# A change to a kernel

A Trainium2 kernel in raw Bass. Each change is traced through the code before it is run; then its result is given, and at the end why.

## The inputs

From the reference program:

~~~python
kernel_name = 'mk_gnn_ffn_d1_gnn_r8_54cc2d'
~~~

The reference program's inputs, by name, type and shape:

~~~text
x: float32 [12500, 256]
src: int32 [212500]
dst: int32 [212500]
edge_weight: float32 [212500]
L0_gnn_W: float32 [256, 256]
L0_gnn_b: float32 [256]
L0_ffn_gate_w: float32 [256, 8]
L0_ffn_gate_b: float32 [8]
L0_ffn_W1: float32 [8, 256, 512]
L0_ffn_b1: float32 [8, 512]
L0_ffn_W2: float32 [8, 512, 256]
L0_ffn_b2: float32 [8, 256]
~~~

## The kernel

This version passes the check below. Parts that the changes do not touch are left out, as marked.

~~~python
from contextlib import ExitStack
from dataclasses import dataclass, field
import concourse.bass as bass
from concourse import mybir
F32 = mybir.dt.float32
I32 = mybir.dt.int32
ALU = mybir.AluOpType
ACT = mybir.ActivationFunctionType
AX = mybir.AxisListType
P = 128
N, D = 12500, 256
E_EDGES = 212500
NX, H = 8, 512
KD = D // P
KH = H // P
EPS = 1e-5
CG = 8
GROUP = CG * P
NG = -(-E_EDGES // GROUP)
assert NG % 2 == 0
NCH = NG * CG
W = 80
WG = 64
MAX_WINDOWS = NG + N // WG + 1
R = 3
NT = -(-N // P)
LAST = N - (NT - 1) * P
NPAD = NT * P
RING = 16
# ... lines 30 to 51 stand in the diff
LBLOCKS = [(b, min(LB, LJ - b)) for b in range(0, LJ, LB)]
# ... lines 53 to 62 stand in the diff
        g += 1
    return g
@dataclass
class Turn:
# ... lines 67 to 73 left out
    choose: int = -1
    place: int = -1
    refill: int = -1
# ... lines 77 to 89 stand in the diff
        if with_sums:
            t.gather = tau if tau < NG else -1
            t.sums = tau - 1 if 0 <= tau - 1 < NG else -1
            t.add = tau - 2 if 0 <= tau - 2 < NG else -1
        busy = with_sums and tau < NG
# ... lines 95 to 110 left out
        for k in range(NK):
            end = PARTS[k][1] - 1
# ... lines 113 to 121 left out
        for _ in range(2 if busy else 4):
# ... lines 123 to 128 left out
        waiting = open_to - item_next
        n_steps = (1 + (waiting > 6 and tau % 2 == 0)) if busy else 3
        for _ in range(n_steps):
# ... lines 132 to 136 left out
            if any(i >= 0 for i in step):
                t.steps.append(step)
            seq = [*seq[1:], entering]
        if turns and 0 <= turns[-1].linear < NT - XB:
# ... lines 141 to 149 stand in the diff
    return sum(t.linear >= 0 for t in PLAN[:g + 2])
for _g in range(NG):
    assert PER_GROUP * _g + BAND + W <= (RING + freed_before(_g)) * P
for _turn in PLAN:
    if _turn.linear >= 0:
        assert group_of_tile(_turn.linear) <= PLAN.index(_turn) - 2
# ... lines 156 to 161 stand in the diff
    with ExitStack() as s:
        sb = lambda name, shape, dt=F32: s.enter_context(nc.sbuf_tensor(name, shape, dt))
        ring = lambda name, n, shape, dt=F32: [sb(f"{name}{i}", shape, dt) for i in range(n)]
        sem = lambda name: s.enter_context(nc.semaphore(name))
        sems = lambda name, n: [sem(f"{name}{i}") for i in range(n)]
        B_SUM, B_TURN, B_XI, B_H, B_HT, B_Y, B_NODE, B_GATE = [
            s.enter_context(nc.psum_tensor(f"bank{i}", [P, 512], F32)) for i in range(8)]
        acc = sb("acc", [P, KD, RCOLS + W])
        w1, w2 = sb("w1", [P, NX, KD, H]), sb("w2", [P, NX, KH, D])
        b1T, b2B = sb("b1T", [P, NX * KH]), sb("b2B", [P, NX, D])
        gnn_wT, gnn_bB = sb("gnn_wT", [P, KD, D]), sb("gnn_bB", [P, D])
# ... lines 173 to 183 stand in the diff
        in_win, sums_n = sb("in_win", [P, CG]), sb("sums_n", [W, D])
        pre_rows = [a[:, 2 * i:2 * i + 2].rearrange("p e k n -> p (e k n)").rearrange("p (j f) -> p j f", f=D) for a in (w1, w2) for i in range(NX // 2)]
        pre_bn, pre_mv = ring("pre_bn", 2, [P, LB, 6]), ring("pre_mv", 2, [P, LB, 2])
        pre_std, pre_rstd, pre_shift = (sb(n, [P, LBUF, LB]) for n in ("pre_std", "pre_rstd", "pre_shift"))
        eps = sb("eps", [P, 1])
        x_t = ring("x_t", XB, [P, D])
# ... lines 190 to 192 left out
        xs = sb("xs", [P, XR, XW])
        xs_i = xs[:].bitcast(I32)
        xnT = sb("xnT", [P, KD, P])
        prob, prob2, mask1, mask2, cand, both, pos = (sb(n, [P, NTM, NX]) for n in ("prob", "prob2", "mask1", "mask2", "cand", "both", "pos"))
        count_et, upto_et = sb("count_et", [P, NX * NTM]), sb("upto_et", [P, NX * NTM])
        keep_et = {n: sb(f"keep_et{n}", [P, NX * n]) for n in sorted(set(SIZES))}
# ... lines 199 to 215 stand in the diff
        set_zero, set_iota, set_rest, dve_set, flag_set, pre_step = sem("set_zero"), sem("set_iota"), sem("set_rest"), sem("dve_set"), sem("flag_set"), sem("pre_step")
        pre_in, pre_out = sems("pre_in", LBUF), sems("pre_out", LBUF)
        pre_stats, pre_aggr, pre_root, pre_inv, pre_coef, pre_norm = (
            sem("pre_stats"), sem("pre_aggr"), sem("pre_root"), sem("pre_inv"), sem("pre_coef"), sem("pre_norm"))
        rows_in, spread_ready = sems("rows_in", R), sem("spread_ready")
        summed, sums_n_ready, sums_turned, added, zeroed, folded = (
            sem("summed"), sem("sums_n_ready"), sem("sums_turned"), sem("added"), sem("zeroed"), sem("folded"))
        x_in, x_biased, lin_summed, x1_ready, x1_out = sems("x_in", XB), sem("x_biased"), sem("lin_summed"), sem("x1_ready"), sems("x1_out", XB)
        ln_stats, ln_aggr, ln_root, coef_ready, xn_ready = sem("ln_stats"), sem("ln_aggr"), sem("ln_root"), sem("coef_ready"), sem("xn_ready")
        xn_turned, xnT_ready, logits_done = sem("xn_turned"), sem("xnT_ready"), sem("logits_done")
# ... lines 226 to 234 stand in the diff
        block = s.enter_context(nc.Block())
        in_idx = [xs_i[:, q, 0:CG] for q in range(2)]
        def tile(t):
            return acc[:, :, t % RING * P:(t % RING + 1) * P]
        def valid_rows(t):
            return LAST if t == NT - 1 else P
# ... lines 241 to 248 left out
        def wait_sent(eng, k):
            eng.wait_ge(sent[k], 32 * SIZES[k])
        def part_of_item(i):
            return min(k for k in range(NK) if i < sure_items(k))
        def slot_runs(k):
            t0, t1 = PARTS[k]
            cut = min(t1, (t0 // XR + 1) * XR)
            return [(t0, cut - t0)] + ([(cut, t1 - cut)] if cut < t1 else [])
        @block.gpsimd
        def _(pool):
# ... lines 259 to 265 stand in the diff
                    pool.indirect_dma_start(rows[q][:, c, :], None, xhat,
                                            bass.IndirectOffsetOnAxis(ap=src_t[:, g * CG + c:g * CG + c + 1], axis=0)).then_inc(rows_in[q], 16)
            pool.wait_ge(set_zero, 1)
            pool.affine_select(out=ident[:], in_=ident[:], compare_op=ALU.not_equal, fill=1.0, base=0,
                               pattern=[[-1, P]], channel_multiplier=1)
# ... lines 271 to 278 stand in the diff
                           allow_small_or_imprecise_dtypes=True).then_inc(set_rest, 1)
            pool.wait_ge(src_in, 16)
            for q in range(LBUF):
# ... lines 282 to 284 left out
            def send(t):
                k, n = PART_OF[t], valid_rows(t)
                pool.wait_ge(routed, k + 1)
# ... lines 288 to 303 stand in the diff
                        if t.gather >= R:
                            pool.wait_ge(summed, t.gather - R + 1)
                        gather(t.gather, t.gather % R)
# ... lines 307 to 314 stand in the diff
                        pool.wait_ge(idx_ready, v * 2 + q - 1)
                        pool.sem_inc(rows_begun, 1)
                        for c in range(CG):
                            pool.indirect_dma_start(
                                rows[q][:, c, :], None, xhat,
                                bass.IndirectOffsetOnAxis(ap=in_idx[q][:, c:c + 1], axis=0)).then_inc(rows_in[q], 16)
            either(pool, turns, general)
        @block.sync
        def _(sp):
            def load_rows(b):
# ... lines 325 to 328 left out
                if b == NLB - 1:
                    sp.dma_start(pre_rows[q][0:LREST, n, :], x[P * LJ:N]).then_inc(pre_in[q], 16)
            def store_rows(b):
# ... lines 332 to 334 left out
                if b == NLB - 1:
                    sp.dma_start(xhat[P * LJ:N], pre_rows[q][0:LREST, n, :]).then_inc(pre_out[q], 16)
            for b in range(4):
                load_rows(b)
# ... lines 339 to 345 stand in the diff
                load_rows(b)
            for to, a in ((gnn_wT[:], gnn_wT_in), (gnn_bB[:], gnn_b.partition_broadcast(P))):
                sp.dma_start(to, a).then_inc(node_params, 16)
            for to, a in ((gate_wS[:], gate_w), (gate_bB[:], gate_b.partition_broadcast(P))):
                sp.dma_start(to, a).then_inc(gate_params, 16)
            def load_x(t):
                n = valid_rows(t)
                if t >= XB:
                    sp.wait_ge(xn_ready, t - XB + 1)
                    sp.wait_ge(x1_out[t % XB], 16 * (t // XB))
                sp.dma_start(x_t[t % XB][0:n, :], x[t * P:t * P + n, :]).then_inc(x_in[t % XB], 16)
            for b in range(NLB):
                store_rows(b)
                if b + LBUF - 2 >= LBUF and b + LBUF - 2 < NLB:
                    load_rows(b + LBUF - 2)
# ... lines 361 to 375 stand in the diff
            def load_xi(i):
                k = part_of_item(i)
# ... lines 378 to 389 stand in the diff
                sp.dma_start(tile(t), sums_d[:, :, t * P:(t + 1) * P]).then_inc(refilled[t % 4], 16)
            def turns(plan, fast):
                for t in plan:
                    if t.refill >= 0:
                        refill(t.refill)
                    if t.load_x >= 0:
                        load_x(t.load_x)
# ... lines 397 to 409 stand in the diff
                cols, size = KD * (RCOLS + W), KD * (NPAD + WG)
                n = 0
# ... lines 412 to 417 left out
                with sp.Fori(0, NG // 2) as v:
                    for q in range(2):
# ... lines 420 to 422 left out
                        base = sp.value_load(base_i[:, bass.ds(g, 1)], min_val=0, max_val=N - 1)
                        with sp.Fori(w0, w_end) as w:
                            at = nc.s_assert_within(base + (w - w0) * WG, 0, NPAD,
                                                    skip_runtime_bounds_check_because="the window holds a node below N")
                            here = sums_d[:, :, bass.ds(at, WG)]
                            sp.wait_ge(win_stored, w * 16 + 16)
                            sp.dma_start(win_sums, here).then_inc(win_loaded, 16)
                            sp.wait_ge(win_added, w + 1)
                            sp.dma_start(here, win_sums).then_inc(win_stored, 16)
# ... lines 432 to 435 left out
        def _(pe):
            pe.wait_ge(set_rest, 1)
            pe.wait_ge(dve_set, 1)
# ... lines 439 to 445 left out
            def sums(g):
                q = g % R
                pe.wait_ge(rows_in[q], 16 * CG * (g // R + 1))
                pe.wait_ge(spread_ready, g + 1)
                if g:
                    pe.wait_ge(sums_n_ready, g)
                for c in range(CG):
                    done = nc.tensor.matmul(B_SUM[0:W, 0:D], spread[g % 2][:, c, :], rows[q][:, c, :],
                                            start=c == 0, stop=c == CG - 1)
                done.then_inc(summed, 1)
# ... lines 456 to 494 left out
            def turn_xi(i):
                pe.wait_ge(xi_in[i % XI], 16 * (i // XI + 1))
                if i:
                    pe.wait_ge(xiT_ready, i)
                for b in range(KD):
                    done = nc.tensor.transpose(B_XI[:, b * P:(b + 1) * P], xi[i % XI][:, b * P:(b + 1) * P], ident[:])
                done.then_inc(xi_turned, 1)
            def up(i):
                if i == 0:
                    pe.wait_ge(w_in, 16 * 2 * NX)
                pe.wait_ge(listed, part_of_item(i) + 1)
                e = pe.value_load(item_e[:, i:i + 1], min_val=0, max_val=NX - 1)
                pe.wait_ge(xiT_ready, i + 1)
                if i:
                    pe.wait_ge(h_ready, i)
# ... lines 510 to 512 left out
                done.then_inc(h_summed, 1)
            def turn_h(i):
                pe.wait_ge(h_ready, i + 1)
                if i:
                    pe.wait_ge(hT_ready, i)
                for j in range(KH):
                    done = nc.tensor.transpose(B_HT[:, j * P:(j + 1) * P], h_sb[i % 2][:, j * P:(j + 1) * P], ident[:])
                done.then_inc(h_turned, 1)
            def down(i):
                e = pe.value_load(item_e[:, i:i + 1], min_val=0, max_val=NX - 1)
                pe.wait_ge(hT_ready, i + 1)
                if i:
                    pe.wait_ge(y_ready, i)
# ... lines 526 to 528 left out
                done.then_inc(y_summed, 1)
# ... lines 530 to 539 left out
            def turns(plan, fast):
                for t in plan:
                    for a, b, _, _ in t.steps[:1]:
# ... lines 543 to 550 stand in the diff
                        linear(t.linear, fast)
                    for a, _, c, _ in t.steps[:1]:
                        step_down(a, c)
                    if t.gate >= 0:
# ... lines 555 to 560 stand in the diff
            def general():
                with pe.Fori(0, NG // 2) as v:
                    for q in range(2):
                        w0 = pe.value_load(win_start[:, bass.ds(v * 2 + q, 1)], min_val=0, max_val=MAX_WINDOWS)
                        w_end = pe.value_load(win_start[:, bass.ds(v * 2 + q + 1, 1)], min_val=1, max_val=MAX_WINDOWS)
                        with pe.Fori(w0, w_end) as w:
                            pe.wait_ge(rows_in[q], v * (16 * CG) + 16 * CG)
# ... lines 568 to 575 left out
        def _(act):
# ... lines 577 to 586 left out
            act.wait_ge(dve_set, 1)
# ... lines 588 to 600 left out
            act.dma_start(b2B[:].rearrange("p e f -> p (e f)"), b2.rearrange("e f -> (e f)").partition_broadcast(P)).then_inc(b2_in, 16)
            act.dma_start(b1T[:], b1_in).then_inc(b1_in_sem, 16)
            def copy_sums(g):
# ... lines 604 to 606 left out
                nc.scalar.activation(sums_n[:], B_SUM[0:W, 0:D], ACT.Copy).then_inc(sums_n_ready, 1)
            def normalise(t):
                if t >= XR:
                    wait_sent(act, PART_OF[t - XR])
                act.wait_ge(coef_ready, t + 1)
                nc.scalar.activation(xs[:, t % XR, 0:D], x_t[t % XB][:], ACT.Identity,
                                     bias=shift[t % XB][:], scale=rstd[t % XB][:]).then_inc(xn_ready, 1)
            def copy_xnT(t):
# ... lines 615 to 617 left out
                nc.scalar.activation(xnT[:].rearrange("p k n -> p (k n)"), B_GATE[:, D:2 * D], ACT.Copy).then_inc(xnT_ready, 1)
            def exponent(k):
                act.wait_ge(exp_ready, k + 1)
                nc.scalar.activation(prob[:, 0:SIZES[k], :], prob[:, 0:SIZES[k], :], ACT.Exp).then_inc(exp_done, 1)
            def copy_xiT(i):
                act.wait_ge(xi_turned, i + 1)
                if i >= 2:
                    act.wait_ge(h_summed, i - 1)
                nc.scalar.activation(xiT[i % 2][:].rearrange("p k n -> p (k n)"), B_XI[:, 0:D], ACT.Copy).then_inc(xiT_ready, 1)
            def copy_h(i):
                act.wait_ge(h_summed, i + 1)
                if i >= 2:
                    act.wait_ge(h_turned, i - 1)
                nc.scalar.activation(h_sb[i % 2][:], B_H[:], ACT.Copy).then_inc(h_ready, 1)
            def gelu(i):
                if i == 0:
                    act.wait_ge(b1_in_sem, 16)
                act.wait_ge(listed, part_of_item(i) + 1)
                e = act.value_load(item_e[:, i:i + 1], min_val=0, max_val=NX - 1)
                act.wait_ge(h_turned, i + 1)
                if i >= 2:
                    act.wait_ge(y_summed, i - 1)
# ... lines 640 to 642 left out
                done.then_inc(hT_ready, 1)
# ... lines 644 to 648 left out
            def turns(plan, fast):
# ... lines 650 to 667 left out
            def general():
                with act.Fori(1, NG // 2) as v:
                    for q in range(2):
                        act.wait_ge(win_group, v * 2 + q - 1)
                        nc.scalar.activation(in_idx[q], src_t[:, bass.ds((v * 2 + q) * CG, CG)], ACT.Copy).then_inc(idx_ready, 1)
            either(act, turns, general)
# ... lines 674 to 682 stand in the diff
                nc.vector.memset(keep_et[n][:], 1.0)
            nc.vector.memset(blank[:], 0.0).then_inc(dve_set, 1)
            pre = [0]
            def first_then(instruction):
                instruction.then_inc(pre_step, 1)
                pre[0] += 1
                dve.wait_ge(pre_step, pre[0])
            dve.wait_ge(base_in, 16)
            dve.wait_ge(last_in, 16)
            dve.wait_ge(set_iota, 1)
            first_then(nc.vector.tensor_copy(base_f[:], base_i[:]))
# ... lines 694 to 722 stand in the diff
                q, (_, n) = b % LBUF, LBLOCKS[b]
                some = [(P, j) for j in range(n)] + ([(LREST, n)] if b == NLB - 1 else [])
# ... lines 725 to 734 left out
            def coefficients(b):
# ... lines 736 to 741 left out
                nc.vector.scalar_tensor_tensor(pre_shift[:, q, :], pre_mv[b % 2][:, :, 0], -1.0, pre_rstd[:, q, :],
                                               op0=ALU.mult, op1=ALU.mult).then_inc(pre_coef, 1)
# ... lines 744 to 755 left out
            def add_group(g, n_clear):
                at = dve.value_load(base_m[:, g:g + 1], min_val=0, max_val=RCOLS - 1)
                here = acc[:, :, bass.ds(at, W)]
# ... lines 759 to 763 left out
                nc.vector.tensor_tensor(here, here, B_TURN[:, 0:KD * W].rearrange("p (k w) -> p k w", k=KD),
                                        op=ALU.add).then_inc(added, 1)
            def fold(m, n_added):
                dve.wait_ge(added, n_added)
                nc.vector.tensor_tensor(acc[:, :, 0:W], acc[:, :, 0:W], acc[:, :, RCOLS:], op=ALU.add).then_inc(folded, 1)
                dve.wait_ge(folded, m)
                nc.vector.memset(acc[:, :, RCOLS:], 0.0)
            def add_x(t):
# ... lines 772 to 774 left out
                dve.wait_ge(x_in[b], 16 * (t // XB + 1))
                nc.vector.tensor_tensor(x_t[b][:], x_t[b][:], gnn_bB[:], op=ALU.add).then_inc(x_biased, 1)
            def node(t, fast):
# ... lines 778 to 780 left out
                nc.vector.tensor_tensor(x_t[b][:], x_t[b][:], B_NODE[:, 0:D], op=ALU.add).then_inc(x1_ready, 1)
# ... lines 782 to 784 left out
                nc.vector.bn_stats(bn6[:], x_t[b][:]).then_inc(ln_stats, 1)
# ... lines 786 to 796 left out
                nc.vector.scalar_tensor_tensor(shift[b][:], mv2[:, 0:1], -1.0, rstd[b][:], op0=ALU.mult, op1=ALU.mult).then_inc(coef_ready, 1)
            steps = [0]
            def then(instruction):
                instruction.then_inc(route_step, 1)
                steps[0] += 1
                dve.wait_ge(route_step, steps[0])
            def per_tile(a, n):
                return a[:, 0:n].unsqueeze(2).to_broadcast([P, n, NX])
            def per_expert(a, n):
                return a[:].unsqueeze(1).to_broadcast([P, n, NX])
            def softmax(k):
                n, t1 = SIZES[k], PARTS[k][1]
                pr = prob[:, 0:n, :]
                dve.wait_ge(logits_done, t1)
# ... lines 811 to 813 left out
                nc.vector.tensor_tensor(pr, pr, per_tile(top, n), op=ALU.subtract).then_inc(exp_ready, 1)
            def choose(k):
                n, t1 = SIZES[k], PARTS[k][1]
# ... lines 817 to 829 left out
                if t1 == NT:
                    for mk in (m1, m2):
                        then(nc.vector.tensor_scalar(mk[:, n - 1, :], mk[:, n - 1, :], valid[:], None, op0=ALU.mult))
                nc.vector.tensor_tensor(bo, m1, m2, op=ALU.add).then_inc(mask_ready, 1)
                dve.wait_ge(mask_ready, k + 1)
# ... lines 835 to 841 stand in the diff
                m1, m2, cd, bo, ps = (a[:, 0:n, :] for a in (mask1, mask2, cand, both, pos))
                counts, upto = count_et[:, 0:NX * n], upto_et[:, 0:NX * n]
                end_old, end = queue_end[k % 2], queue_end[1 - k % 2]
# ... lines 845 to 848 left out
                then(nc.vector.tensor_tensor(end[:], end_old[:], by_expert(upto)[:, :, n - 1], op=ALU.add))
                then(nc.vector.tensor_tensor(upto, upto, counts, op=ALU.subtract))
                then(nc.vector.tensor_tensor(ps, by_expert(upto).rearrange("p e t -> p t e"), per_expert(end_old, n), op=ALU.add))
                nc.vector.tensor_tensor(ps, ps, B_GATE[:, 0:n * NX].rearrange("p (t e) -> p t e", e=NX), op=ALU.add).then_inc(gate_free, 1)
                dve.wait_ge(gate_free, k + 1)
# ... lines 854 to 874 stand in the diff
                for e in range(NX - 1):
# ... lines 876 to 886 stand in the diff
                    then(nc.vector.tensor_tensor(item_f[:, here], item_f[:, here], item_t[:, here], op=ALU.add))
                else:
                    then(nc.vector.tensor_copy(item_f[:, here], item_new[:, here]))
                then(nc.vector.tensor_copy(item_b[:, here], item_f[:, here]))
                nc.vector.tensor_scalar(item_e[:, here], item_b[:, here], BLOCKS.bit_length() - 1, None,
                                        op0=ALU.arith_shift_right).then_inc(listed, 1)
            def result(i):
                if i == 0:
                    dve.wait_ge(b2_in, 16)
# ... lines 896 to 908 stand in the diff
                for t in plan:
                    if t.add >= 0:
                        add_group(t.add, n_clear)
# ... lines 912 to 917 left out
                    for a, _, _, _ in t.steps[:1]:
                        if a >= 0:
                            result(a)
# ... lines 921 to 926 stand in the diff
                        choose(t.choose)
                    if t.place >= 0:
                        place(t.place)
                    for a, _, _, _ in t.steps[1:]:
                        if a >= 0:
                            result(a)
            def general():
                dve.sem_inc(win_ready, 1)
                with dve.Fori(0, NG // 2) as v:
                    for q in range(2):
# ... lines 937 to 942 left out
                        with dve.Fori(w0, w_end) as w:
# ... lines 944 to 949 left out
                            nc.vector.tensor_scalar(in_win[:], in_win[:], float(WG), None, op0=ALU.subtract).then_inc(win_ready, 1)
                            dve.wait_ge(win_summed, w + 1)
                            dve.wait_ge(win_loaded, w * 16 + 16)
                            nc.vector.tensor_tensor(win_sums, win_sums, B_SUM[:, 0:KD * WG].rearrange("p (k w) -> p k w", k=KD),
                                                    op=ALU.add).then_inc(win_added, 1)
# ... lines 955 to 980 left out
def kernel(**inputs):
# ... lines 982 to 986 left out
    arrays, args = {}, []
    for name in _INS:
# ... lines 989 to 994 stand in the diff
~~~

## The check

Each version is built for the chip and then run in the instruction-level simulator with its race detector on. The run must end, and the outputs must be finite and agree with the reference within bounds. A version can fail by a data race, a semaphore race, a deadlock, NaN or inf, wrong values, a read of memory that it has not written, or a refusal by the build. The simulator fills memory that was never written with NaN and refuses most reads of bytes that still belong to an earlier tile. The race detector takes semaphore waits and drains, with what follows from them, as order. Queue order serves between TensorE's matmuls and transposes, except in the row-tile case below; on another engine it does not order a compute instruction's write after an earlier compute instruction's read, whatever the distance. It also counts as data races, when nothing orders them, two engines on one PSUM bank and 32-partition quadrant, reads included; two matmuls from different row tiles of one tiling mode into one bank and quadrant; and two Pool instructions in which different Q7 cores both read or both write the same 16 partitions, the cores being counted from each operand's start partition. A wait on an engine's compute instruction covers its earlier compute instructions. Most reads of SBUF or PSUM bytes last written under another tensor's name are refused, padding included.

## Change 1, to the kernel above

~~~diff
--- before.py
+++ after.py
@@ -30,22 +30,26 @@
 RCOLS = RING * P
 BAND = 60
 PER_GROUP = N * GROUP / E_EDGES
-SIZES = (6, 8, 8, 8, 8, 8, 8, 8, 8, 6, 4, 4, 4, 4, 2, 2, 2)
+EPOCH_SIZES = ((6, 8, 8, 8), (8, 8, 8, 8), (8, 6, 4, 4), (4, 4), (2, 2, 2))
+SIZES = tuple(n for e in EPOCH_SIZES for n in e)
 assert sum(SIZES) == NT
 PARTS = [(sum(SIZES[:k]), sum(SIZES[:k + 1])) for k in range(len(SIZES))]
 PART_OF = [k for k, n in enumerate(SIZES) for _ in range(n)]
 NK = len(PARTS)
+NE = len(EPOCH_SIZES)
+EPOCH_OF = [m for m, e in enumerate(EPOCH_SIZES) for _ in e]
+EPOCH_TILES = [sum(sum(e) for e in EPOCH_SIZES[:m]) for m in range(NE + 1)]
 NTM = max(SIZES)
 XR = 16
-XW = 268
+XW = D + 2 * NX
 C_CW, C_ID = D, D + NX
 S = 16384
 BLOCKS = S // P
-DUMMY = NX * BLOCKS - 1
-NI = (2 * N + NX * (P - 1)) // P
+EPOCH_ITEMS = [(2 * (min(N, b * P) - a * P) + NX * (P - 1)) // P for a, b in zip(EPOCH_TILES, EPOCH_TILES[1:])]
+FIRST_ITEM = [sum(EPOCH_ITEMS[:m]) for m in range(NE + 1)]
+NI = FIRST_ITEM[-1]
 XI = 6
 XB = 3
-OUT_ROWS = N + P
 LB = 8
 LJ = N // P
 LREST = N - LJ * P
@@ -53,10 +57,18 @@
 NLB = len(LBLOCKS)
 LBUF = 8
 MAGIC = 0x5F3759DF
+def ends_epoch(k):
+    return k == NK - 1 or EPOCH_OF[k + 1] != EPOCH_OF[k]
+def starts_epoch(k):
+    return k == 0 or EPOCH_OF[k - 1] != EPOCH_OF[k]
 def sure_items(k):
-    return NI if k == NK - 1 else max(0, (2 * PARTS[k][1] * P - NX * (P - 1)) // P)
+    m = EPOCH_OF[k]
+    if ends_epoch(k):
+        return FIRST_ITEM[m + 1]
+    return FIRST_ITEM[m] + max(0, (2 * (PARTS[k][1] - EPOCH_TILES[m]) * P - NX * (P - 1)) // P)
 def most_items(k):
-    return NI if k == NK - 1 else 2 * PARTS[k][1]
+    m = EPOCH_OF[k]
+    return FIRST_ITEM[m + 1] if ends_epoch(k) else FIRST_ITEM[m] + 2 * (PARTS[k][1] - EPOCH_TILES[m])
 def group_of_tile(t):
     g = 0
     while g < NG - 1 and PER_GROUP * (g + 1) - BAND < (t + 1) * P:
@@ -77,13 +89,15 @@
     sends: list = field(default_factory=list)
     steps: list = field(default_factory=list)
     results: list = field(default_factory=list)
+    fetches: list = field(default_factory=list)
+    combines: list = field(default_factory=list)
 def plan(with_sums):
     turns = []
     seq = [-1, -1, -1]
     lin = gate = tau = 0
     part_done, sent_at = {}, {}
     soft_at, choose_at, place_at = {}, {}, {}
-    send_next, item_next, step_no = 0, 0, 0
+    send_next, item_next, fetch_next, result_at = 0, 0, 0, {}
     lin_at, gate_at, refill_at = {}, {}, {}
     while True:
         t = Turn()
@@ -141,9 +155,18 @@
             t.load_x = turns[-1].linear + XB
         if turns:
             t.results = [s[0] for s in turns[-1].steps if s[0] >= 0]
+            t.combines = turns[-1].fetches
+        for i in t.results:
+            result_at[i] = tau
+        for _ in range(1 if busy else 2):
+            if fetch_next < NT:
+                m = EPOCH_OF[PART_OF[fetch_next]]
+                if result_at.get(FIRST_ITEM[m + 1] - 1, tau) < tau - (1 if busy else 0):
+                    t.fetches.append(fetch_next)
+                    fetch_next += 1
         turns.append(t)
         tau += 1
-        if t.results and t.results[-1] == NI - 1:
+        if t.combines and t.combines[-1] == NT - 1:
             return turns
 PLAN, PLAN_GENERAL = plan(True), plan(False)
 def freed_before(g):
@@ -156,6 +179,9 @@
 def build(nc, x, src, dst, wgt_in, first, last, gnn_wT_in, gnn_b, gate_w, gate_b, w1_in, b1_in, w2_in, b2, out):
     slots = nc.dram_tensor("slots", (NX * S, XW), F32, kind="Internal").ap()
     sums_d = nc.dram_tensor("sums_d", (P, KD, NPAD + WG), F32, kind="Internal").ap()
+    results = nc.dram_tensor("results", (2 * NPAD + 2 * NX * P, D), F32, kind="Internal").ap()
+    result_pairs = results[0:2 * NPAD].rearrange("(c n) f -> n c f", c=2)
+    x1_d = nc.dram_tensor("x1_d", (N, D), F32, kind="Internal").ap()
     xhat = nc.dram_tensor("xhat", (N, D), F32, kind="Internal").ap()
     blocks = slots.rearrange("(n p) f -> n p f", p=P)
     x_main, xhat_main = (a[0:P * LJ].rearrange("(p j) f -> p j f", p=P) for a in (x, xhat))
@@ -173,11 +199,11 @@
         gate_wS, gate_bB = sb("gate_wS", [P, KD, NX]), sb("gate_bB", [P, NX])
         ident, below, ones = sb("ident", [P, P]), sb("below", [P, P]), sb("ones", [P, P])
         iota_w, part_iota, valid = sb("iota_w", [P, W]), sb("part_iota", [P, 1]), sb("valid", [P, 1])
-        rev, id_base = sb("rev", [P, NX]), sb("id_base", [P, XR], I32)
+        rev, id_base, id_t = sb("rev", [P, NX]), sb("id_base", [P, NTM]), sb("id_t", [P, NTM])
+        result_i = ring("result_i", 2, [P, 1], I32)
         src_t, dst_rel, wgt = sb("src_t", [P, NCH], I32), sb("dst_rel", [P, NCH]), sb("wgt", [P, NCH])
-        base_b = sb("base_b", [P, NG], I32)
         base_i, base_m, last_i, base_f = sb("base_i", [1, NG], I32), sb("base_m", [1, NG], I32), sb("last_i", [1, NG], I32), sb("base_f", [1, NG])
-        win_start, wins_i, wins_f, iota_g = sb("win_start", [1, NG + 1], I32), sb("wins_i", [1, NG], I32), sb("wins_f", [1, NG]), sb("iota_g", [1, NG])
+        win_start = sb("win_start", [1, NG + 1], I32)
         flags, wide_f, wide = sb("flags", [1, 8]), sb("wide_f", [1, 1]), sb("wide", [1, 1], I32)
         rows = ring("rows", R, [P, CG, D])
         spread = ring("spread", 2, [P, CG, W])
@@ -199,17 +225,19 @@
         top, top_r, slot_f = sb("top", [P, NTM]), sb("top_r", [P, NTM]), sb("slot_f", [P, NTM, 2])
         slot_i = sb("slot_i", [P, NT, 2], I32)
         queue_end = ring("queue_end", 2, [P, NX])
-        end_i, up_i, block_i = sb("end_i", [1, NX], I32), sb("up_i", [1, NX], I32), sb("block_i", [1, NX], I32)
+        round_i, end_i, up_i, block_i = sb("round_i", [P, NX], I32), sb("end_i", [1, NX], I32), sb("up_i", [1, NX], I32), sb("block_i", [1, NX], I32)
         block_f = ring("block_f", 2, [1, NX])
         new_n, upto_n, off, off_step = sb("new_n", [1, NX]), ring("upto_n", 2, [1, NX]), sb("off", [1, NX]), sb("off_step", [1, NX])
         item_iota, item_f = sb("item_iota", [1, NI]), sb("item_f", [1, NI])
-        item_new, item_t = sb("item_new", [1, NI]), sb("item_t", [1, NI])
+        item_new, item_t, item_e_f = sb("item_new", [1, NI]), sb("item_t", [1, NI]), sb("item_e_f", [1, NI])
         item_b, item_e = sb("item_b", [1, NI], I32), sb("item_e", [1, NI], I32)
         blank = sb("blank", [P, XW])
-        blank_i = blank[:].bitcast(I32)
+        got, res = ring("got", 2, [P, 2, D]), ring("res", 2, [P, D])
         xi = ring("xi", XI, [P, XW])
-        xi_i = [a[:].bitcast(I32) for a in xi]
+        empty = xi[0]
         xiT, h_sb, hT, y_sb = ring("xiT", 2, [P, KD, P]), ring("h_sb", 2, [P, H]), ring("hT", 2, [P, KH, P]), ring("y_sb", 2, [P, D])
+        base_b = hT[0][:].rearrange("p k n -> p (k n)")[:, 0:NG].bitcast(I32)
+        wins_i, wins_f, iota_g = h_sb[0][0:1, 0:NG].bitcast(I32), h_sb[0][0:1, NG:2 * NG], h_sb[1][0:1, 0:NG]
         win_sums = xiT[0][:, :, 0:WG]
         src_in, edges_in, base_in, last_in, wgt_loaded = sem("src_in"), sem("edges_in"), sem("base_in"), sem("last_in"), sem("wgt_loaded")
         node_params, gate_params, w_in, b2_in, b1_in_sem = sem("node_params"), sem("gate_params"), sem("w_in"), sem("b2_in"), sem("b1_in")
@@ -226,9 +254,10 @@
         exp_ready, exp_done, mask_ready, ranked, gate_free, routed, listed, route_step = (
             sem("exp_ready"), sem("exp_done"), sem("mask_ready"), sem("ranked"), sem("gate_free"), sem("routed"), sem("listed"), sem("route_step"))
         sent, blank_out, tails_in = sems("sent", NK), sem("blank_out"), sem("tails_in")
-        xi_in, xi_turned, xiT_ready, h_summed, h_ready, h_turned, hT_ready, y_summed, y_biased, y_ready, result_in = (
+        xi_in, xi_turned, xiT_ready, h_summed, h_ready, h_turned, hT_ready, y_summed, y_biased, y_ready, y_out, result_i_ready = (
             sems("xi_in", XI), sem("xi_turned"), sem("xiT_ready"), sem("h_summed"), sem("h_ready"), sem("h_turned"), sem("hT_ready"),
-            sem("y_summed"), sem("y_biased"), sem("y_ready"), sem("result_in"))
+            sem("y_summed"), sem("y_biased"), sem("y_ready"), sems("y_out", 2), sem("result_i_ready"))
+        got_in, res_in, half_added, res_ready, res_out = sems("got_in", 2), sems("res_in", 2), sem("half_added"), sem("res_ready"), sems("res_out", 2)
         idx_ready, rows_begun, win_ready, win_spread, win_summed, win_loaded, win_added, win_stored, win_group, cleared = (
             sem("idx_ready"), sem("rows_begun"), sem("win_ready"), sem("win_spread"), sem("win_summed"), sem("win_loaded"), sem("win_added"), sem("win_stored"), sem("win_group"), sem("cleared"))
         refilled = sems("refilled", 4)
@@ -259,7 +288,7 @@
             nc.gpsimd.memset(ones[:], 1.0)
             nc.gpsimd.memset(ident[:], 0.0).then_inc(set_zero, 1)
             nc.gpsimd.iota(iota_w[:], pattern=[[1, W]], base=0, channel_multiplier=0, allow_small_or_imprecise_dtypes=True)
-            nc.gpsimd.iota(iota_g[:], pattern=[[1, NG]], base=0, channel_multiplier=0,
+            nc.gpsimd.iota(iota_g, pattern=[[1, NG]], base=0, channel_multiplier=0,
                            allow_small_or_imprecise_dtypes=True).then_inc(set_iota, 1)
             def gather(g, q):
                 for c in range(CG):
@@ -271,8 +300,8 @@
             pool.affine_select(out=below[:], in_=ones[:], compare_op=ALU.is_gt, fill=0.0, base=0,
                                pattern=[[1, P]], channel_multiplier=-1)
             nc.gpsimd.iota(part_iota[:], pattern=[[0, 1]], base=0, channel_multiplier=1, allow_small_or_imprecise_dtypes=True)
+            nc.gpsimd.iota(id_base[:], pattern=[[P, NTM]], base=0, channel_multiplier=1, allow_small_or_imprecise_dtypes=True)
             nc.gpsimd.iota(rev[:], pattern=[[-1, NX]], base=NX, channel_multiplier=0, allow_small_or_imprecise_dtypes=True)
-            nc.gpsimd.iota(id_base[:], pattern=[[P, XR]], base=0, channel_multiplier=1)
             nc.gpsimd.iota(queue_end[0][:], pattern=[[S, NX]], base=0, channel_multiplier=0, allow_small_or_imprecise_dtypes=True)
             nc.gpsimd.iota(block_f[0][:], pattern=[[BLOCKS, NX]], base=0, channel_multiplier=0, allow_small_or_imprecise_dtypes=True)
             nc.gpsimd.iota(item_iota[:], pattern=[[1, NI]], base=0, channel_multiplier=0,
@@ -288,16 +317,10 @@
                 for c in range(2):
                     pool.indirect_dma_start(slots, bass.IndirectOffsetOnAxis(ap=slot_i[0:n, t, c:c + 1], axis=0),
                                             xs[0:n, t % XR, :], None).then_inc(sent[k], 16)
-            def add_result(i, k_new):
-                if k_new:
-                    t1 = PARTS[part_of_item(i)][1]
-                    for b in range(XB):
-                        pool.wait_ge(x1_out[b], 16 * len(range(b, t1, XB)))
+            def scatter_result(i):
                 pool.wait_ge(y_ready, i + 1)
-                if i:
-                    pool.wait_ge(result_in, 16 * i)
-                pool.indirect_dma_start(out, bass.IndirectOffsetOnAxis(ap=xi_i[i % XI][:, C_ID:C_ID + 1], axis=0),
-                                        y_sb[i % 2][:], None, compute_op=ALU.add).then_inc(result_in, 16)
+                pool.indirect_dma_start(results, bass.IndirectOffsetOnAxis(ap=result_i[i % 2][:], axis=0),
+                                        y_sb[i % 2][:], None).then_inc(y_out[i % 2], 16)
             def turns(plan, fast):
                 for t in plan:
                     if t.gather >= 2:
@@ -307,8 +330,7 @@
                     for u in t.sends:
                         send(u)
                     for i in t.results:
-                        add_result(i, i == 0 or part_of_item(i) != part_of_item(i - 1))
-                pool.wait_ge(result_in, 16 * NI)
+                        scatter_result(i)
             def general():
                 with pool.Fori(1, NG // 2) as v:
                     for q in range(2):
@@ -339,7 +361,7 @@
             sp.dma_start(base_i[:], first).then_inc(base_in, 16)
             sp.dma_start(last_i[:], last).then_inc(last_in, 16)
             sp.dma_start(dst_rel[:].bitcast(I32), dst).then_inc(edges_in, 16)
-            sp.dma_start(base_b[:], first.rearrange("o g -> (o g)").partition_broadcast(P)).then_inc(edges_in, 16)
+            sp.dma_start(base_b, first.rearrange("o g -> (o g)").partition_broadcast(P)).then_inc(edges_in, 16)
             sp.dma_start(wgt[:], wgt_in).then_inc(wgt_loaded, 16)
             sp.dma_start(src_t[:], src).then_inc(src_in, 16)
             for b in range(4, LBUF):
@@ -361,15 +383,15 @@
             for t in range(XB):
                 load_x(t)
             sp.wait_ge(dve_set, 2)
-            sp.dma_start(blocks[DUMMY], blank[:]).then_inc(blank_out, 16)
-            sp.dma_start(out[N:OUT_ROWS, :], blank[:, 0:D]).then_inc(blank_out, 16)
-            sp.wait_ge(blank_out, 32)
+            for e in range(NX):
+                sp.dma_start(blocks[(e + 1) * BLOCKS - 1], empty[:]).then_inc(blank_out, 16)
+            sp.wait_ge(blank_out, 16 * NX)
             def store_x1(t):
                 n = valid_rows(t)
                 sp.wait_ge(x1_ready, t + 1)
-                sp.dma_start(out[t * P:t * P + n, :], x_t[t % XB][0:n, :]).then_inc(x1_out[t % XB], 16)
-            def fill_tails():
-                sp.wait_ge(routed, NK)
+                sp.dma_start(x1_d[t * P:t * P + n, :], x_t[t % XB][0:n, :]).then_inc(x1_out[t % XB], 16)
+            def fill_tails(k):
+                sp.wait_ge(routed, k + 1)
                 for e in range(NX):
                     at = sp.value_load(end_i[:, e:e + 1], min_val=0, max_val=NX * S - 2 * P)
                     sp.dma_start(slots[bass.ds(at, P), :], blank[:]).then_inc(tails_in, 16)
@@ -378,12 +400,27 @@
                 if i == 0 or part_of_item(i - 1) != k:
                     sp.wait_ge(listed, k + 1)
                     wait_sent(sp, k)
-                    if k == NK - 1:
-                        sp.wait_ge(tails_in, 16 * NX)
+                    if ends_epoch(k):
+                        sp.wait_ge(tails_in, 16 * NX * (EPOCH_OF[k] + 1))
                 if i >= XI:
-                    sp.wait_ge(result_in, 16 * (i - XI + 1))
-                at = sp.value_load(item_b[:, i:i + 1], min_val=0, max_val=DUMMY)
+                    sp.wait_ge(y_ready, i - XI + 1)
+                at = sp.value_load(item_b[:, i:i + 1], min_val=0, max_val=NX * BLOCKS - 1)
                 sp.dma_start(xi[i % XI][:], blocks[bass.ds(at, 1)].rearrange("o p f -> p (o f)")).then_inc(xi_in[i % XI], 16)
+            def load_results(t, first):
+                n, b = valid_rows(t), t % 2
+                if first:
+                    last = FIRST_ITEM[EPOCH_OF[PART_OF[t]] + 1]
+                    for q in range(2):
+                        sp.wait_ge(y_out[q], 16 * len(range(q, last, 2)))
+                sp.wait_ge(x1_out[t % XB], 16 * (t // XB + 1))
+                if t >= 2:
+                    sp.wait_ge(res_out[b], 16 * (t // 2))
+                sp.dma_start(res[b][0:n, :], x1_d[t * P:t * P + n, :]).then_inc(res_in[b], 16)
+                sp.dma_start(got[b][0:n], result_pairs[t * P:t * P + n]).then_inc(got_in[b], 16)
+            def store_out(t):
+                n, b = valid_rows(t), t % 2
+                sp.wait_ge(res_ready, t + 1)
+                sp.dma_start(out[t * P:t * P + n, :], res[b][0:n, :]).then_inc(res_out[b], 16)
             def refill(t):
                 if t >= 4:
                     sp.wait_ge(lin_summed, t - 3)
@@ -397,13 +434,16 @@
                     for step in t.steps:
                         if step[3] >= 0:
                             load_xi(step[3])
+                    for u in t.combines:
+                        store_out(u)
+                    for u in t.fetches:
+                        load_results(u, u in EPOCH_TILES)
                     if t.linear >= 0:
                         store_x1(t.linear)
-                    if t.place == NK - 1:
-                        fill_tails()
-                for b in range(XB):
-                    sp.wait_ge(x1_out[b], 16 * len(range(b, NT, XB)))
-                sp.wait_ge(result_in, 16 * NI)
+                    if t.place >= 0 and ends_epoch(t.place):
+                        fill_tails(t.place)
+                for b in range(2):
+                    sp.wait_ge(res_out[b], 16 * (NT // 2))
             def general():
                 clear = acc[:].rearrange("p k n -> p (k n)")
                 flat = sums_d.rearrange("p k n -> p (k n)")
@@ -543,8 +583,6 @@
                         step_up(a, b)
                     if t.add >= 0:
                         turn_sums(t.add)
-                    if t.sums >= 0:
-                        sums(t.sums)
                     if t.gate >= 0:
                         turn_node(t.gate)
                     if t.linear >= 0:
@@ -555,6 +593,8 @@
                         logits(t.gate)
                     if t.choose >= 0:
                         rank(t.choose)
+                    if t.sums >= 0:
+                        sums(t.sums)
                     for a, b, c, _ in t.steps[1:]:
                         step_up(a, b)
                         step_down(a, c)
@@ -674,9 +714,10 @@
         @block.vector
         def _(dve):
             nc.vector.memset(eps[:], EPS)
-            nc.vector.memset(xs[:, :, C_ID + 1:], 0.0)
             nc.vector.memset(acc[:], 0.0)
             nc.vector.memset(item_f[:], 0.0)
+            for a in got + res:
+                nc.vector.memset(a[:], 0.0)
             for a in pre_mv:
                 nc.vector.memset(a[:], 1.0)
             for n in keep_et:
@@ -694,29 +735,32 @@
             nc.vector.tensor_scalar(base_m[:], base_i[:], RCOLS - 1, None, op0=ALU.bitwise_and)
             nc.vector.memset(win_start[:, 0:1], 0)
             first_then(nc.vector.tensor_tensor(last_i[:], last_i[:], base_i[:], op=ALU.subtract))
-            first_then(nc.vector.tensor_copy(wins_f[:], last_i[:]))
-            first_then(nc.vector.tensor_reduce(flags[:, 0:1], wins_f[:], axis=AX.X, op=ALU.max))
-            first_then(nc.vector.scalar_tensor_tensor(base_f[:], iota_g[:], -PER_GROUP, base_f[:], op0=ALU.mult, op1=ALU.add))
+            first_then(nc.vector.tensor_copy(wins_f, last_i[:]))
+            first_then(nc.vector.tensor_reduce(flags[:, 0:1], wins_f, axis=AX.X, op=ALU.max))
+            first_then(nc.vector.scalar_tensor_tensor(base_f[:], iota_g, -PER_GROUP, base_f[:], op0=ALU.mult, op1=ALU.add))
             nc.vector.tensor_reduce(flags[:, 1:2], base_f[:], axis=AX.X, op=ALU.max)
             first_then(nc.vector.tensor_reduce(flags[:, 2:3], base_f[:], axis=AX.X, op=ALU.min))
             nc.vector.tensor_scalar(flags[:, 3:4], flags[:, 0:1], float(W), None, op0=ALU.is_ge)
             nc.vector.tensor_scalar(flags[:, 4:5], flags[:, 1:2], float(BAND), None, op0=ALU.is_gt)
             first_then(nc.vector.tensor_scalar(flags[:, 5:6], flags[:, 2:3], float(-BAND), None, op0=ALU.is_lt))
             first_then(nc.vector.tensor_reduce(wide_f[:], flags[:, 3:6], axis=AX.X, op=ALU.max))
-            nc.vector.tensor_scalar(wins_i[:], last_i[:], WG.bit_length() - 1, None, op0=ALU.arith_shift_right)
+            nc.vector.tensor_scalar(wins_i, last_i[:], WG.bit_length() - 1, None, op0=ALU.arith_shift_right)
             first_then(nc.vector.tensor_copy(wide[:], wide_f[:]))
             dve.wait_ge(set_rest, 1)
-            first_then(nc.vector.tensor_scalar(wins_f[:], wins_i[:], 1.0, None, op0=ALU.add))
-            first_then(nc.vector.tensor_tensor_scan(base_f[:], acc[0:1, 0, 0:NG], wins_f[:], 0.0, op0=ALU.add, op1=ALU.add))
+            first_then(nc.vector.tensor_scalar(wins_f, wins_i, 1.0, None, op0=ALU.add))
+            first_then(nc.vector.tensor_tensor_scan(base_f[:], acc[0:1, 0, 0:NG], wins_f, 0.0, op0=ALU.add, op1=ALU.add))
             nc.vector.tensor_copy(win_start[:, 1:NG + 1], base_f[:])
             nc.vector.tensor_scalar(valid[:], part_iota[:], float(LAST), None, op0=ALU.is_lt)
             for n in keep_et:
                 nc.vector.memset(keep_et[n][:, 0::n], 0.0)
-            nc.vector.tensor_scalar(blank_i[:, C_ID:C_ID + 1], id_base[:, 0:1], N, None, op0=ALU.add).then_inc(dve_set, 1)
+            first_then(nc.vector.scalar_tensor_tensor(blank[:, C_ID:], id_base[:, 0:NX], float(2 * NPAD), blank[:, C_ID:],
+                                                      op0=ALU.add, op1=ALU.add))
+            nc.vector.memset(empty[:, 0:C_ID], 0.0)
+            nc.vector.tensor_scalar(empty[:, C_ID:], blank[:, C_ID:], float(NX * P), None, op0=ALU.add).then_inc(dve_set, 1)
             dve.wait_ge(edges_in, 32)
             first_then(nc.vector.tensor_tensor(dst_rel[:].rearrange("p (g c) -> p g c", c=CG),
                                                dst_rel[:].bitcast(I32).rearrange("p (g c) -> p g c", c=CG),
-                                               base_b[:].unsqueeze(2).to_broadcast([P, NG, CG]), op=ALU.subtract))
+                                               base_b.unsqueeze(2).to_broadcast([P, NG, CG]), op=ALU.subtract))
             dve.sem_inc(flag_set, 1)
             dve.wait_ge(wgt_loaded, 16)
             def moments(b):
@@ -835,7 +879,9 @@
                 for t0, m in slot_runs(k):
                     a, b = t0 - PARTS[k][0], t0 % XR
                     nc.vector.tensor_tensor(xs[:, b:b + m, C_CW:C_CW + NX], prob[:, a:a + m, :], both[:, a:a + m, :], op=ALU.mult)
-                    nc.vector.tensor_scalar(xs_i[:, b:b + m, C_ID], id_base[:, 0:m], float(t0 * P), None, op0=ALU.add)
+                    then(nc.vector.tensor_scalar(id_t[:, 0:m], id_base[:, 0:m], float(t0 * P), None, op0=ALU.add))
+                    then(nc.vector.scalar_tensor_tensor(xs[:, b:b + m, C_ID:C_ID + NX], mask2[:, a:a + m, :], float(NPAD), per_tile(id_t, m),
+                                                        op0=ALU.mult, op1=ALU.add))
             def place(k):
                 n = SIZES[k]
                 t0, t1 = PARTS[k]
@@ -854,21 +900,30 @@
                 for c, mk in enumerate((m1, m2)):
                     then(nc.vector.tensor_tensor(cd, mk, ps, op=ALU.mult))
                     then(nc.vector.tensor_reduce(slot_f[:, 0:n, c], cd, axis=AX.X, op=ALU.add))
-                if k == NK - 1:
+                if ends_epoch(k):
+                    if EPOCH_OF[k]:
+                        dve.wait_ge(tails_in, 16 * NX * EPOCH_OF[k])
                     nc.vector.tensor_copy(end_i[:], end[0:1, :])
                 nc.vector.tensor_copy(slot_i[:, t0:t1, :], slot_f[:, 0:n, :]).then_inc(routed, 1)
+                if ends_epoch(k):
+                    dve.wait_ge(routed, k + 1)
+                    then(nc.vector.tensor_scalar(round_i[:], end[:], float(P - 1), None, op0=ALU.add))
+                    then(nc.vector.tensor_scalar(round_i[:], round_i[:], -P, None, op0=ALU.bitwise_and))
+                    then(nc.vector.tensor_copy(end[:], round_i[:]))
                 list_items(k, end)
             def list_items(k, end):
-                lo, hi = (sure_items(k - 1) if k else 0), most_items(k)
+                lo, hi = (FIRST_ITEM[EPOCH_OF[k]] if starts_epoch(k) else sure_items(k - 1)), most_items(k)
                 here = slice(lo, hi)
                 fb, fb_old, up, up_old = block_f[1 - k % 2], block_f[k % 2], upto_n[k % 2], upto_n[1 - k % 2]
-                then(nc.vector.tensor_scalar(up_i[:], end[0:1, :], float(P - 1 if k == NK - 1 else 0), None, op0=ALU.add))
+                then(nc.vector.tensor_copy(up_i[:], end[0:1, :]))
                 then(nc.vector.tensor_scalar(block_i[:], up_i[:], P.bit_length() - 1, None, op0=ALU.arith_shift_right))
                 then(nc.vector.tensor_copy(fb[:], block_i[:]))
                 then(nc.vector.tensor_tensor(new_n[:], fb[:], fb_old[:], op=ALU.subtract))
                 then(nc.vector.tensor_tensor_scan(up[:], ones[0:1, 0:NX], new_n[:], 0.0, op0=ALU.mult, op1=ALU.add))
-                if k:
+                if not starts_epoch(k):
                     then(nc.vector.tensor_scalar(up[:], up[:], up_old[:, NX - 1:NX], None, op0=ALU.add))
+                elif k:
+                    then(nc.vector.tensor_scalar(up[:], up[:], float(FIRST_ITEM[EPOCH_OF[k]]), None, op0=ALU.add))
                 then(nc.vector.tensor_tensor(off[:], fb[:], up[:], op=ALU.subtract))
                 then(nc.vector.tensor_tensor(off_step[:, 0:NX - 1], off[:, 1:NX], off[:, 0:NX - 1], op=ALU.subtract))
                 then(nc.vector.tensor_scalar(item_new[:, here], item_iota[:, here], off[:, 0:1], None, op0=ALU.add))
@@ -876,11 +931,14 @@
                     then(nc.vector.tensor_scalar(item_t[:, here], item_iota[:, here], up[:, e:e + 1], off_step[:, e:e + 1],
                                                  op0=ALU.is_ge, op1=ALU.mult))
                     then(nc.vector.tensor_tensor(item_new[:, here], item_new[:, here], item_t[:, here], op=ALU.add))
-                if k == NK - 1:
-                    then(nc.vector.tensor_scalar(item_t[:, here], item_iota[:, here], up[:, NX - 1:NX], float(2 * DUMMY), op0=ALU.is_ge, op1=ALU.mult))
+                if ends_epoch(k):
+                    then(nc.vector.tensor_scalar(item_t[:, here], item_iota[:, here], up[:, NX - 1:NX], None, op0=ALU.subtract))
+                    then(nc.vector.tensor_scalar(item_e_f[:, here], item_t[:, here], 0.0, None, op0=ALU.is_ge))
+                    then(nc.vector.tensor_scalar(item_t[:, here], item_t[:, here], float(BLOCKS), float(BLOCKS - 1), op0=ALU.mult, op1=ALU.add))
+                    then(nc.vector.tensor_tensor(item_t[:, here], item_t[:, here], item_new[:, here], op=ALU.subtract))
+                    then(nc.vector.tensor_tensor(item_t[:, here], item_t[:, here], item_e_f[:, here], op=ALU.mult))
                     then(nc.vector.tensor_tensor(item_new[:, here], item_new[:, here], item_t[:, here], op=ALU.add))
-                    then(nc.vector.tensor_scalar(item_new[:, here], item_new[:, here], float(DUMMY), None, op0=ALU.min))
-                if k:
+                if not starts_epoch(k):
                     then(nc.vector.tensor_tensor(item_new[:, here], item_new[:, here], item_f[:, here], op=ALU.subtract))
                     then(nc.vector.scalar_tensor_tensor(item_t[:, here], item_iota[:, here], up_old[:, NX - 1:NX], item_new[:, here],
                                                         op0=ALU.is_ge, op1=ALU.mult))
@@ -896,13 +954,21 @@
                 dve.wait_ge(listed, part_of_item(i) + 1)
                 e = dve.value_load(item_e[:, i:i + 1], min_val=0, max_val=NX - 1)
                 if i >= 2:
-                    dve.wait_ge(result_in, 16 * (i - 1))
+                    dve.wait_ge(y_out[i % 2], 16 * (i // 2))
+                nc.vector.tensor_copy(result_i[i % 2][:], xi[i % XI][:, bass.ds(e + C_ID, 1)]).then_inc(result_i_ready, 1)
                 dve.wait_ge(y_summed, i + 1)
                 nc.vector.tensor_tensor(y_sb[i % 2][:], B_Y[:, 0:D], b2B[:, bass.ds(e, 1), :].rearrange("p o f -> p (o f)"),
                                         op=ALU.add).then_inc(y_biased, 1)
                 dve.wait_ge(y_biased, i + 1)
                 nc.vector.tensor_scalar(y_sb[i % 2][:], y_sb[i % 2][:], xi[i % XI][:, bass.ds(e + C_CW, 1)], None,
                                         op0=ALU.mult).then_inc(y_ready, 1)
+            def combine(t):
+                b = t % 2
+                dve.wait_ge(res_in[b], 16 * (t // 2 + 1))
+                dve.wait_ge(got_in[b], 16 * (t // 2 + 1))
+                nc.vector.tensor_tensor(res[b][:], res[b][:], got[b][:, 0, :], op=ALU.add).then_inc(half_added, 1)
+                dve.wait_ge(half_added, t + 1)
+                nc.vector.tensor_tensor(res[b][:], res[b][:], got[b][:, 1, :], op=ALU.add).then_inc(res_ready, 1)
             def turns(plan, fast):
                 steps[0] = 0
                 n_clear = 0
@@ -921,6 +987,8 @@
                     if t.linear >= 0:
                         node(t.linear, fast)
                         n_clear += fast
+                    for u in t.combines:
+                        combine(u)
                     if t.softmax >= 0:
                         softmax(t.softmax)
                     if t.choose >= 0:
@@ -989,6 +1057,6 @@
         a = np.ascontiguousarray(laid[name])
         arrays["in_" + name] = a
         args.append(nc.dram_tensor("in_" + name, a.shape, mybir.dt.from_np(a.dtype), kind="ExternalInput").ap())
-    out = nc.dram_tensor("out_nodes", (OUT_ROWS, D), F32, kind="ExternalOutput").ap()
+    out = nc.dram_tensor("out_nodes", (N, D), F32, kind="ExternalOutput").ap()
     build(nc, *args, out)
-    return run_bass_kernel_spmd(nc, [arrays], core_ids=[0]).results[0]["out_nodes"][:N]
+    return run_bass_kernel_spmd(nc, [arrays], core_ids=[0]).results[0]["out_nodes"]
~~~

### Trace

1. The diff, in order.
- Constants: `EPOCH_SIZES` makes 5 epochs, XW 268→272, `NI` comes from `EPOCH_ITEMS`, and DUMMY and OUT_ROWS go.
- `sure_items` and `most_items` become per epoch; `plan` gains `fetches` and `combines`.
- DRAM: `results`, `x1_d`. SBUF: `id_base` becomes F32 [P,8]; new `id_t`, `result_i`, `got`, `res`, `item_e_f`, `round_i`. `base_b`, `wins_*` and `iota_g` become views of `hT[0]` and `h_sb`; `empty` is `xi[0]`.
- Semaphores: `y_out`, `result_i_ready`, `got_in`, `res_in`, `half_added`, `res_ready`, `res_out` replace `result_in`.
- Pool: `scatter_result` replaces the accumulate. Sync: 8 empty blocks, `x1_d`, tails per epoch, `load_results`, `store_out`.
- PE: `sums` moves after `rank`. Vector: setup, id columns, `place` rounding, `list_items`, `result`, `combine`. Output is (N, D).

2. Constants. The epochs hold 30, 32, 22, 8 and 6 tiles. Items: (7680+1016)//128=67, then 71, 51, 23, and (1448+1016)//128=19. `NI`=231. C_ID=264 and C_ID+8=272=XW, so the removed `xs` memset left no unwritten column: `choose` writes 256..271.

3. Space, in bytes per partition. acc 17024, w1+w2 65536, b1T+b2B 8320, gnn 3072, edge arrays 19968, rows+spread 29696, xs 17408, item arrays 6468, base_* and win_start 4164, xi 6528, xiT/h_sb/hT/y_sb 12288, got+res 6144, x_t 3072. Those sum to 199688. Routing arrays, blank, ident/below/ones, sums_n, xnT, pre_* and other small ones add about 11 KB, giving near 211 KB against about 212,800. A few small declarations are left out. No overflow shows.

4. Do the aliases collide? NG=208, so `base_b` takes 208 of 512 columns, and `wins_i` and `wins_f` take 0..415 of `h_sb[0]`. Those bytes are written later by `gelu`, after `act.wait_ge(listed, ...)`, and by `copy_h`, after `h_summed`, which follows PE's `listed` wait. `listed` is incremented by Vector long after setup. Closed.

5. Blank and empty. `first_then(...)` on `blank[:, C_ID:]` reads `id_base` after `dve.wait_ge(set_rest, 1)`. Blank ids are 25088+128e+p, and empty ids add 1024. The largest is 27135, below the 25088+2048 rows of `results`. Sync waits `dve_set` 2 before storing either, and waits `blank_out` 128 before `load_xi(0)` overwrites `xi[0]`. Closed.

6. Ids. For a real row the id is node + NPAD·mask2, and `result_pairs` reads n and n+12544. Each real row is written once. Excess item j goes to block (j+1)·128−1, expert j, with at most 7 excess items, so dummy ids differ within an epoch. Values agree.

7. `combine`. Tile t=0: `res_in[0]`≥16, `got_in[0]`≥16; t=2: 32. Sync reuses a buffer after `res_out[b]`≥16·(t//2). `load_results` at an epoch's first tile waits both `y_out` totals; for last=67 these are 16·34 and 16·33. Last tile: 84 rows loaded, the rest finite, left by tile 95. The counts hold.

8. PE order. `sums(t.sums)` now follows `logits` and `rank`, which need ScalarE and Vector. ScalarE's turn order (650 to 667) is left out, so whether `copy_sums` precedes `copy_xnT` there cannot be decided. No finding rests on it.

9. `result(i)`: does anything order its new read of `xi` after the load? The lines are `dve.wait_ge(listed, ...)`, `dve.wait_ge(y_out[i % 2], 16 * (i // 2))`, then `nc.vector.tensor_copy(result_i[i % 2][:], xi[i % XI][:, bass.ds(e + C_ID, 1)])`, and only then `dve.wait_ge(y_summed, i + 1)`. The DMA signals `xi_in[i % XI]`, awaited by PE in `turn_xi(i)`. In the old code the only Vector read of `xi` came after `y_summed`, which carries that order. Now the copy has `listed` (Vector's own), `y_out` of item i−2, and whatever came before.

10. Does an earlier wait cover it? A middle item: `result(i-1)` waited `y_summed`≥i. The pipeline steps take item i through `turn_xi` before `down(i-1)` while items are consecutive, so that covers it. Item 0 with sums running: `add_group` comes first in the turn and, if its left-out lines wait for `sums_turned`, PE issues that after `step_up` of the first step, hence after `turn_xi(0)`. Covered on that reading.

11. The tail. Items 212..230 belong to epoch 4. For part 15, `sure_items` gives 8//128=0, so all 19 open only after the last `place`. Tile 97 needs group 207, so linear is at turn 209 or later, and place some turns after. Epoch 3's 23 items open around turn 206 and run three steps a turn from turn 208, so they may be exhausted first, leaving empty steps. Then `result(212)` follows no recent PE signal: no add, no linear, no softmax. `y_summed`≥212 was met before `turn_xi(212)`, and the `combine` waits name other DMAs. The copy can run while the load of `xi[212 % 6]` is in flight, an unordered read against a DMA write. The exact turn numbers lie in left-out plan lines.

12. A second order, `fill_tails`: it writes slots [end, end+128), crossing the rounded end where the next epoch begins. `send(t)` waits only `routed, k+1`, and `place` waits `tails_in` only if `ends_epoch(k)`. Is the next epoch's first part ordered after the tails? One path is `load_xi` of the ending part, whose `tails_in` wait reaches Vector via PE. Between part 13 and part 14 there are about four turns (linear from 198 and from 202), while all epoch 3's items wait for part 13's sends and any backlog. The scatter can then be issued with the tail DMA unordered. The Trainium skill's DMA page on bandwidth and descriptors says nothing orders DMAs across engines short of the completion semaphore, so queue placement does not help.

13. Weighing. Both finds are missing orders on memory; each depends on plan distances partly unseen. A deadlock from step 8 is possible but not shown. Values, indices and space come out right. The likeliest first failure is a data race, at the tail/send overlap or at the early `xi` read.

Verdict before the run: it fails with a data race (chance of passing: 36 in 100).

### Result

The version failed with a data race.

~~~text
RaceCondition: Single-core race (core 0)
READ(xi2) without proper synchronization with prior op WRITE(xi2) that updates xi_in2 to 576, but this READ only waited on xi_in2 >= 560. The prior op is SDMA packets on HWDGE queue of SP (qSPDynamicHW) engines 0,1,2,3,4,5,6,7,8,9,10,11,12,13,14,15 (#744 on engine 0).
Prior Instruction I-13424 :  SP DMACopy out=[dt.float32@xi2_set:[[272, 128], [1, 272]], R64[SP_bcreg0_lo:SP_bcreg0_hi]] in=[dt.float32@slots_set:R[SP_tmp_13422][[272, 128], [1, 272]], R64[SP_bcreg0_lo:SP_bcreg0_hi]] queue=qSPDynamicHW mode=Copy oob_is_err=True cce_op=AluOpType.bypass single_packet=False ant_dge_precooked=True  update:S[xi_in2]+=16
Current Instruction I-101455 : DVE TensorCopy out=[dt.int32@result_i0_set:[[1, 128], [1, 1]]] in=[dt.float32@xi2_set:R[DVE_tmp_101460][[272, 128], [1, 1]]]  update:S[result_i_ready]++1
~~~

## Trying a fix

Steps 9 to 11 found this: `xi_in2` at 576 is the 36th load of `xi2`, item 212, while Vector knew only 560. `result(212)` copies the id column before `y_summed` ≥ 213. Moving the copy below that wait restores the old order through `turn_xi`.

~~~diff
--- before.py
+++ after.py
@@ -956,6 +956,6 @@
                 if i >= 2:
                     dve.wait_ge(y_out[i % 2], 16 * (i // 2))
+                dve.wait_ge(y_summed, i + 1)
                 nc.vector.tensor_copy(result_i[i % 2][:], xi[i % XI][:, bass.ds(e + C_ID, 1)]).then_inc(result_i_ready, 1)
-                dve.wait_ge(y_summed, i + 1)
                 nc.vector.tensor_tensor(y_sb[i % 2][:], B_Y[:, 0:D], b2B[:, bass.ds(e, 1), :].rearrange("p o f -> p (o f)"),
                                         op=ALU.add).then_inc(y_biased, 1)
~~~

`y_summed` at i + 1 follows `down(i)`, which on PE follows the `xi_in` wait of `turn_xi(i)`, so every id copy sees its load. The copy still follows the `y_out` wait and precedes `y_ready`, so the scatter and the reload of `xi` stay ordered. No count or space changes. The tail overlap of step 12 could still show, but item 212 comes after all sends of epoch 4. The last combines have not been reached and carry the remaining risk. Chance of passing: 85 in 100.

The patched version passed the check.

The run confirms the order through `y_summed`; the patched version was not run on a chip. The patch cures the fault without a new wait or count. It gives up only the chance for the id copy to run before `down(i)` ends. A wait on `xi_in[i % XI]` before the copy would be another place to mend. The tail overlap of step 12 and the last combines, which the forecast left open, brought no report.

## Why change 1 failed

The rule is the checker's: a read needs a wait or an explicit drain that covers the write it reads. Before the change, `result` read `xi` only after `y_summed`, and Pool took its row ids from `xi_i` after `y_ready`, so both reads stood behind PE's wait on the load. The DMA page of the Trainium skill says that data has landed only once the full completion count has arrived. A chip could therefore copy a stale id and scatter rows to wrong places.

The trace in hindsight. The trace's forecast of a data race was right. Steps 9 and 11 decided it, and step 11 named the item exactly. Recomputed and sound: epoch items 67, 71, 51, 23, 19; the space sum 199688; `NG` = 208; largest id 27135.

Step 12 is false for the checked run: "The scatter can then be issued with the tail DMA unordered". The patched version has those same lines and no race was reported. All 23 items of epoch 3 belong to part 13, since `sure_items` of part 12 also adds 8//128 = 0. Each is loaded behind `tails_in`, so a `result` of one before the next `place` likely carries the order. Step 13 left the two finds unranked.

Step 8's deadlock doubt is settled by the passing run. Steps 8, 10 and 11 rested partly on left-out lines.

To carry over. When a change adds a read of a DMA-loaded buffer on an engine that never waits on the load's own semaphore, check that the wait carrying the order stands before the new read, and test it at the first item after a pipeline gap, where the previous item's wait no longer covers it.
